# A change to a kernel

A Trainium2 kernel in Tile for eight cores. Each change is traced through the code before it is run; then its result is given, and at the end why.

## The inputs

From the reference program:

~~~python
kernel_name = 'mk_seq_preln_d1_jaxref_r8_8ba3ef'
~~~

The reference program's inputs, by name, type and shape, before any split over the cores:

~~~text
L0_attn_x: bfloat16 [4, 1024, 128]
L0_attn_Wq: bfloat16 [128, 128]
L0_attn_bq: bfloat16 [128]
L0_attn_Wk: bfloat16 [128, 128]
L0_attn_bk: bfloat16 [128]
L0_attn_Wv: bfloat16 [128, 128]
L0_attn_bv: bfloat16 [128]
L0_attn_Wo: bfloat16 [128, 128]
L0_attn_bo: bfloat16 [128]
L0_ffn_Wg: bfloat16 [128, 8]
L0_ffn_Ws1: bfloat16 [128, 256]
L0_ffn_Ws3: bfloat16 [128, 256]
L0_ffn_Ws2: bfloat16 [256, 128]
L0_ffn_We1: bfloat16 [8, 128, 256]
L0_ffn_We3: bfloat16 [8, 128, 256]
L0_ffn_We2: bfloat16 [8, 256, 128]
~~~

## The kernel

This version passes the check below.

~~~python
from contextlib import ExitStack
import ml_dtypes
import numpy as np
from concourse import bass, mybir
BF = mybir.dt.bfloat16
FH = mybir.dt.float16
F32 = mybir.dt.float32
ACT = mybir.ActivationFunctionType
ALU = mybir.AluOpType
ENG = mybir.EngineType
EPS = 1e-5
H, NS = 16, 4
SCALE = 1.0 / float(np.sqrt(8.0))
def input_shard_spec():
    return {"L0_attn_x": (("core_a", "core_b"), None, None)}
def kernel(tc, ins, outs):
    nc = tc.nc
    out = outs[0]
    x = ins["L0_attn_x"]
    par = nc.gpsimd.partition_id() & 1
    par_pe = {}
    k = np.arange(128)[:, None]
    i = np.arange(64)[None, :]
    masks = np.stack([np.where(k <= 2 * i + p, 1.0, 0.0) for p in range(2)], 0).astype(ml_dtypes.bfloat16)
    mask_d = nc.inline_tensor(masks, name="causal_masks")
    hm = np.zeros((128, H, 128), np.float16)
    for h in range(H):
        hm[8 * h : 8 * h + 8, h, :] = 1.0
    hm_d = nc.inline_tensor(hm, name="head_masks")
    eyes = np.stack([np.eye(128, dtype=ml_dtypes.bfloat16).view(np.float16), np.eye(128, dtype=np.float16)], 1)
    id_d = nc.inline_tensor(eyes, name="idents_bf_fh")
    with ExitStack() as st:
        cp = st.enter_context(tc.sbuf_pool(name="const", bufs=1))
        wk = st.enter_context(tc.sbuf_pool(name="work", bufs=2))
        pp = st.enter_context(tc.sbuf_pool(name="probs", bufs=10))
        sm = st.enter_context(tc.sbuf_pool(name="small", bufs=4))
        psS = st.enter_context(tc.psum_pool(name="psS", bufs=3))
        psA = st.enter_context(tc.psum_pool(name="psA", bufs=1))
        tl = st.enter_context(tc.sbuf_pool(name="tail", bufs=8))
        x4 = st.enter_context(tc.sbuf_pool(name="x2", bufs=NS))
        x_sb = cp.tile([128, 8, 128], BF, name="x_sb")
        xv = x[0].rearrange("(s p) d -> p s d", p=128)
        idents = cp.tile([128, 2, 128], FH, name="idents")
        ident, idh = idents[:, 0, :].bitcast(BF), idents[:, 1, :]
        wraw = cp.tile([128, 4, 128], BF, name="wraw")
        bqk = cp.tile([128, 2], BF, name="bqk")
        hmask = cp.tile([128, H, 128], FH, name="hmask")
        bvo = cp.tile([128, 2, 128], BF, name="bvo")
        cmask = cp.tile([128, 64], BF, name="cmask")
        xq = cp.tile([128, NS, 128], BF, name="xq")
        wg = cp.tile([128, 8], BF, name="wg")
        w1 = cp.tile([128, 9, 256], BF, name="w1")
        w3 = cp.tile([128, 9, 256], BF, name="w3")
        w2 = cp.tile([128, 9, 2, 128], BF, name="w2")
        def attn_in(nm):
            return ins["L0_attn_" + nm]
        def ffn_in(nm):
            return ins["L0_ffn_" + nm]
        nc.sync.dma_start(out=x_sb[:, 0:2, :], in_=xv[:, 0:2, :])
        nc.scalar.dma_start(out=idents[:], in_=id_d[:, :, :])
        nc.sync.dma_start(out=wraw[:, 0, :], in_=attn_in("Wq")[:, :])
        nc.scalar.dma_start(out=wraw[:, 1, :], in_=attn_in("Wk")[:, :])
        nc.sync.dma_start(out=x_sb[:, 2:4, :], in_=xv[:, 2:4, :])
        nc.sync.dma_start(out=bqk[:, 0:1], in_=attn_in("bq")[:, None])
        nc.sync.dma_start(out=hmask[:, 0:8, :], in_=hm_d[:, 0:8, :])
        nc.sync.dma_start(out=bqk[:, 1:2], in_=attn_in("bk")[:, None])
        nc.sync.dma_start(out=hmask[:, 8:16, :], in_=hm_d[:, 8:16, :])
        nc.sync.dma_start(out=wraw[:, 2, :], in_=attn_in("Wv")[:, :])
        nc.sync.dma_start(out=bvo[:, 0, :], in_=attn_in("bv")[None, :].to_broadcast([128, 128]))
        nc.sync.dma_start(out=x_sb[:, 4:8, :], in_=xv[:, 4:8, :])
        nc.sync.dma_start(out=wraw[:, 3, :], in_=attn_in("Wo")[:, :])
        nc.sync.dma_start(out=bvo[:, 1, :], in_=attn_in("bo")[None, :].to_broadcast([128, 128]))
        nc.sync.dma_start(out=wg[:], in_=ffn_in("Wg")[:, :])
        nc.sync.dma_start(out=w1[:, 8, :], in_=ffn_in("Ws1")[:, :])
        nc.sync.dma_start(out=w3[:, 8, :], in_=ffn_in("Ws3")[:, :])
        nc.sync.dma_start(out=w2[:, 8], in_=ffn_in("Ws2").rearrange("(c f) d -> f c d", f=128))
        nc.sync.dma_start(out=w1[:, 0:8, :], in_=ffn_in("We1").rearrange("e d f -> d e f"))
        nc.sync.dma_start(out=w3[:, 0:8, :], in_=ffn_in("We3").rearrange("e d f -> d e f"))
        for c in range(2):
            nc.sync.dma_start(out=w2[:, 0:8, c, :], in_=ffn_in("We2").rearrange("e (c f) d -> c f e d", f=128)[c])
        nhalf = cp.tile([128, 8], F32, name="nhalf")
        inv_e = cp.tile([128, 8], F32, name="inv_e")
        aall = cp.tile([128, NS, H, 8], FH, name="aall")
        vaug = cp.tile([128, 8, H, 9], BF, name="vaug")
        bqkf = cp.tile([128, 2], F32, name="bqkf")
        wT = cp.tile([128, 3, 128], BF, name="wT")
        woT = cp.tile([128, 128], FH, name="woT")
        epst = cp.tile([128, 1], F32, name="epst")
        xn = cp.tile([128, 8, 128], FH, name="xn")
        xT = cp.tile([128, 8, 128], FH, name="xT")
        kT = cp.tile([128, 8, 128], FH, name="kT")
        qm = [cp.tile([128, H, 128], FH, name=f"qm{j}") for j in range(NS)]
        mv = cp.tile([128, 8, 2], F32, name="mv")
        rstd = cp.tile([128, 8], F32, name="rstd")
        xb = cp.tile([128, NS, 128], F32, name="xb")
        osb = [cp.tile([128, 128], BF, name=f"osb{j}") for j in range(NS)]
        every = [cp.tile([128, 8, 128], BF, name=f"every{j}") for j in range(NS)]
        xTq = xT[:].rearrange("p s t -> p (s t)").rearrange("p (j i t) -> p j i t", j=NS, t=2)
        sched = ExitStack()
        sched.enter_context(tc.manual_schedule(engines={ENG.PE, ENG.Activation, ENG.DVE, ENG.Pool}))
        qs = {}
        def bn(src, mvt):
            stt = sm.tile([128, 6], F32, name="bnst")
            nc.vector.bn_stats(stt[:], src)
            nc.vector.bn_aggr(mvt, stt[:])
        sts = {}
        def p_stats1(j):
            sts[j] = sm.tile([128, 2, 6], F32, name="bnst2")
            for n in range(2):
                nc.vector.bn_stats(sts[j][:, n, :], x_sb[:, 2 * j + n, :])
        def p_stats2(j):
            for n in range(2):
                nc.vector.bn_aggr(mv[:, 2 * j + n, :], sts[j][:, n, :])
        def p_stats(j):
            p_stats1(j)
            p_stats2(j)
        def p_rstd_pool(j):
            sl = slice(2 * j, 2 * j + 2)
            ve = sm.tile([128, 2], F32, name="ve")
            nc.vector.tensor_scalar_add(ve[:], mv[:, sl, 1], EPS)
            nc.gpsimd.tensor_tensor(rstd[:, sl], ve[:], nhalf[:, 0:2], ALU.pow)
        def p_xn(j, eng):
            for s in (2 * j, 2 * j + 1):
                eng.tensor_scalar(xn[:, s, :], x_sb[:, s, :], mv[:, s, 0:1], rstd[:, s : s + 1], ALU.subtract, ALU.mult)
        def p_slot():
            return psA.tile([128, 512], F32, tag="misc", name="pro")
        def p_xT_mm(j, slot=None):
            pt = (p_slot() if slot is None else slot)[:, 0:128].bitcast(FH).rearrange("p (s t) -> p s t", s=2)
            for s in (2 * j, 2 * j + 1):
                nc.tensor.transpose(pt[:, s - 2 * j, :], xn[:, s, :], idh)
            return pt
        def p_xT_cp(j, pt):
            nc.vector.tensor_copy(xT[:, 2 * j : 2 * j + 2, :], pt)
        def p_qk_mm(j, slot=None):
            pk = (p_slot() if slot is None else slot)
            nc.tensor.matmul(pk[:, 0:128], wT[:, 0, :], xTq[:, j, :, bass.ds(par_pe[0], 1)], start=True, stop=True)
            nc.tensor.matmul(pk[:, 256:512], wT[:, 1, :], xT[:, 2 * j : 2 * j + 2, :], start=True, stop=True)
            return pk
        def p_qk_cp(j, pk):
            q = wk.tile([128, 128], FH, name="q")
            qs[j] = q
            nc.vector.tensor_scalar_add(q[:], pk[:, 0:128], bqkf[:, 0:1])
        def p_kT(j, pk, eng):
            kp = pk[:, 256:512].rearrange("p (s t) -> p s t", s=2)
            kt = kT[:, 2 * j : 2 * j + 2, :]
            if eng is nc.scalar:
                nc.scalar.activation(kt, kp, ACT.Identity, bias=bqkf[:, 1:2])
            else:
                eng.tensor_scalar_add(kt, kp, bqkf[:, 1:2])
        def p_qm(j, eng, h0, n):
            eng.tensor_tensor(qm[j][:, h0 : h0 + n, :], qs[j][:].unsqueeze(1).to_broadcast([128, n, 128]), hmask[:, h0 : h0 + n, :], ALU.mult)
        def p_v_mm(j, slot=None):
            pv_ = (p_slot() if slot is None else slot)[:, 256:512].rearrange("p (s t) -> p s t", s=2)
            for s in (2 * j, 2 * j + 1):
                nc.tensor.matmul(pv_[:, s - 2 * j, :], xT[:, s, :], wT[:, 2, :], start=True, stop=True)
            return pv_
        def p_v_cp(j, pv_):
            for s in (2 * j, 2 * j + 1):
                nc.vector.tensor_tensor(
                    vaug[:, s, :, 0:8],
                    pv_[:, s - 2 * j, :].rearrange("p (h d) -> p h d", h=H),
                    bvo[:, 0, :].rearrange("p (h d) -> p h d", h=H),
                    ALU.add,
                )
        def p_wT_mm(n, slot=None):
            pw = (p_slot() if slot is None else slot)[:, 128:192].bitcast(BF)
            nc.tensor.transpose(pw, wraw[:, n, :], ident)
            return pw
        def p_wT_cp(n, pw):
            nc.vector.tensor_copy(woT[:] if n == 3 else wT[:, n, :], pw)
        units = []
        for j in range(NS):
            order = [2 * j, 2 * j + 1] + list(range(2 * j))
            for kb in order:
                if kb == 2 * j + 1:
                    units.append((j, kb, list(range(16)), 64))
                else:
                    units.append((j, kb, list(range(8)), 0))
                    units.append((j, kb, list(range(8, 16)), 0))
        n_u = len(units)
        s_tiles, p_tiles, pv_t = {}, {}, {}
        last_of = {j: max(u for u in range(n_u) if units[u][0] == j) for j in range(NS)}
        pv_left = {j: sum(len(un[2]) for un in units if un[0] == j) for j in range(NS)}
        pv_first = {j: True for j in range(NS)}
        def e_qk(u):
            j, kb, heads, c0 = units[u]
            n = len(heads)
            s = psS.tile([128, 1024], F32, tag="S", name="S")
            s_tiles[u] = s
            for g in range(2):
                hs = heads[g * n // 2 : (g + 1) * n // 2]
                nc.tensor.matmul(
                    s[:, 512 * g : 512 * (g + 1)], kT[:, kb, :], qm[j][:, hs[0] : hs[-1] + 1, c0:128], start=True, stop=True
                )
        def e_exp(u):
            j, kb, heads, c0 = units[u]
            n, w = len(heads), 128 - c0
            p = pp.tile([128, n, w], BF, tag="P", name="P")
            p_tiles[u] = p
            nc.scalar.activation(p[:], s_tiles.pop(u)[:].rearrange("p (h q) -> p h q", h=n), ACT.Exp, scale=SCALE)
            if kb >= 2 * j:
                for g in range(0, n, 8):
                    ph = p[:, g : g + 8, 0:64]
                    nc.gpsimd.tensor_tensor(ph, ph, cmask[:].unsqueeze(1).to_broadcast([128, 8, 64]), ALU.mult)
        def e_pv(u):
            j, kb, heads, c0 = units[u]
            if j not in pv_t:
                pv_t[j] = psA.tile([128, H, 9], F32, tag="pv", name="pv")
            p = p_tiles.pop(u)
            for a, h in enumerate(heads):
                pv_left[j] -= 1
                nc.tensor.matmul(
                    pv_t[j][c0:128, h, :], p[:, a, :], vaug[:, kb, h, :], start=pv_first[j], stop=pv_left[j] == 0, skip_group_check=True
                )
                pv_first[j] = False
        x1s, x2Ts, ys = {}, {}, {}
        def normalise(j):
            pv = pv_t[j]
            rl = sm.tile([128, H], F32, name="rl")
            return [
                lambda: nc.vector.reciprocal(rl[:], pv[:, :, 8]),
                lambda: nc.vector.tensor_tensor(aall[:, j], pv[:, :, 0:8], rl[:].unsqueeze(2).to_broadcast([128, H, 8]), ALU.mult),
            ]
        gates = {}
        def e_gate(key):
            gates[key][0] -= 1
            if gates[key][0]:
                return
            _, pg, ex = gates.pop(key)
            nc.scalar.activation(ex[:], pg[:, :, 0:2], ACT.Exp, scale=-1.0)
        def g_slot_post(js, tag, last):
            n, j0 = len(js), js[0]
            def bank(shape, dt, name):
                return psA.tile(shape, dt, tag=tag, name=name)
            def small(shape, name):
                return sm.tile(shape, F32, name=name + str(n))
            yield []
            pt = bank([128, n, 128], FH, "pat")
            for i in range(n):
                nc.tensor.transpose(pt[:, i, :], aall[:, j0 + i].rearrange("p h d -> p (h d)"), idh)
            yield None
            aT = wk.tile([128, n, 128], FH, name=f"aT{n}")
            yield [lambda: nc.vector.tensor_copy(aT[:], pt[:])]
            po = bank([128, n, 128], F32, "po")
            for i in range(n):
                nc.tensor.matmul(po[:, i, :], aT[:, i, :], woT[:], start=True, stop=True)
            yield None
            x1 = tl.tile([128, n, 128], F32, name=f"x1_{n}")
            mv2 = small([128, n, 2], "mv2")
            stt = small([128, n, 6], "bnst")
            ve = small([128, n], "ve2")
            for i in range(n):
                x1s[j0 + i] = x1[:, i, :]
            yield (
                [lambda: nc.vector.tensor_tensor(x1[:], po[:], xb[:, j0 : j0 + n, :], ALU.add)]
                + [lambda i=i: nc.vector.bn_stats(stt[:, i, :], x1[:, i, :]) for i in range(n)]
                + [lambda i=i: nc.vector.bn_aggr(mv2[:, i, :], stt[:, i, :]) for i in range(n)]
                + [lambda: nc.vector.tensor_scalar_add(ve[:], mv2[:, :, 1], EPS)]
            )
            r2 = small([128, n], "r2")
            nc.gpsimd.tensor_tensor(r2[:], ve[:], nhalf[:, 0:n], ALU.pow)
            yield None
            if not last:
                yield []
                yield None
            xn2 = wk.tile([128, n, 128], FH, name=f"xn2_{n}")
            yield [
                lambda i=i: nc.vector.tensor_scalar(
                    xn2[:, i, :], x1[:, i, :], mv2[:, i, 0:1], r2[:, i : i + 1], ALU.subtract, ALU.mult
                )
                for i in range(n)
            ]
            pt2 = bank([128, n, 128], FH, "pt2")
            for i in range(n):
                nc.tensor.transpose(pt2[:, i, :], xn2[:, i, :], idh)
            yield None
            x2T = x4.tile([128, n, 9, 128], FH, name=f"x2T{n}")
            for i in range(n):
                x2Ts[j0 + i] = x2T[:, i]
            yield [lambda: nc.vector.tensor_copy(x2T[:, :, 8, :], pt2[:])]
            pg = bank([128, n, 8], F32, "pg")
            for i in range(n):
                nc.tensor.matmul(pg[:, i, :], x2T[:, i, 8, :], wg[:], start=True, stop=True)
            yield None
            ex = small([128, n, 2], "ex")
            m8 = small([128, n, 8], "m8")
            mt = small([128, n, 8], "mt")
            rest = small([128, n, 8], "rest")
            keep = small([128, n, 8], "keep")
            k0 = small([128, n, 8], "k0")
            k1 = small([128, n, 8], "k1")
            den = small([128, n], "den")
            rden = small([128, n], "rden")
            wgt = sm.tile([128, n, 8], FH, name=f"wgt{n}")
            lg = small([128, n, 8], "lg")
            def wide(t, c):
                return t[:, :, c : c + 1].to_broadcast([128, n, 8])
            first = [lambda: nc.vector.tensor_copy(lg[:], pg[:])]
            first += [lambda i=i: nc.vector.max(m8[:, i, :], lg[:, i, :]) for i in range(n)]
            if last:
                first.append(lambda: nc.gpsimd.tensor_tensor(ex[:, 0], inv_e[:, 0:2], m8[:, 0, 0:2], ALU.pow))
            else:
                gates[tag] = [2, m8, ex]
            first += [lambda: nc.vector.memset(mt[:, :, 2:8], 3.0e38), lambda: nc.vector.tensor_copy(mt[:, :, 0:2], m8[:, :, 0:2])]
            first += [lambda i=i: nc.vector.match_replace(rest[:, i, :], mt[:, i, :], lg[:, i, :], -3.0e38) for i in range(n)]
            first += [
                lambda: nc.vector.tensor_tensor(keep[:], lg[:], rest[:], ALU.is_gt),
                lambda: nc.vector.tensor_tensor(k0[:], lg[:], wide(m8, 0), ALU.is_equal),
                lambda: nc.vector.tensor_tensor(k0[:], k0[:], keep[:], ALU.mult),
                lambda: nc.vector.tensor_tensor(k1[:], keep[:], k0[:], ALU.subtract),
            ]
            yield first
            yield None
            if not last:
                yield []
                yield None
            ops = [
                lambda: nc.vector.tensor_scalar(ex[:], ex[:], 1.0e37, 1.0, ALU.min, ALU.add),
                lambda: nc.vector.tensor_tensor(den[:], ex[:, :, 0], ex[:, :, 1], ALU.add),
                lambda: nc.vector.tensor_tensor(k0[:], k0[:], wide(ex, 1), ALU.mult),
                lambda: nc.vector.tensor_tensor(k1[:], k1[:], wide(ex, 0), ALU.mult),
                lambda: nc.vector.reciprocal(rden[:], den[:]),
                lambda: nc.vector.tensor_tensor(k0[:], k0[:], k1[:], ALU.add),
                lambda: nc.vector.tensor_tensor(wgt[:], k0[:], rden[:].unsqueeze(2).to_broadcast([128, n, 8]), ALU.mult),
            ]
            xs = [wk.tile([128, 8, 128], FH, name=f"xs{i}") for i in range(n)]
            def scaled(i, c, eng):
                es = slice(4 * c, 4 * c + 4)
                eng.tensor_tensor(
                    xs[i][:, es, :],
                    xn2[:, i, :].unsqueeze(1).to_broadcast([128, 4, 128]),
                    wgt[:, i, es].unsqueeze(2).to_broadcast([128, 4, 128]),
                    ALU.mult,
                )
            def half(i, c, pt3):
                dst, src = x2T[:, i, 4 * c : 4 * c + 4, :], pt3[:, 4 * c : 4 * c + 4, :]
                if i == 2 or last and c == 1:
                    nc.scalar.copy(dst, src)
                else:
                    nc.vector.tensor_copy(dst, src)
            yield ops
            yield None
            yield [lambda c=c: scaled(0, c, nc.vector) for c in range(2)] + [
                lambda c=c: scaled(1, c, nc.gpsimd) for c in range(2) if n > 1
            ]
            for i in range(n):
                pt3 = bank([128, 8, 128], FH, "pt3")
                for e in range(8):
                    nc.tensor.transpose(pt3[:, e, :], xs[i][:, e, :], idh)
                yield None
                nxt = [lambda c=c: scaled(2, c, nc.vector) for c in range(2)] if i == 0 and n > 2 else []
                yield nxt + [lambda i=i, pt3=pt3, c=c: half(i, c, pt3) for c in range(2)]
            yield None
        def mm_h(o, j, e):
            for f in range(2):
                nc.tensor.matmul(o[:, f, :], w1[:, e, 128 * f : 128 * f + 128], x2Ts[j][:, 8, :], start=True, stop=True)
        def mm_g(o, j, e):
            for f in range(2):
                nc.tensor.matmul(o[:, f, :], w3[:, e, 128 * f : 128 * f + 128], x2Ts[j][:, e, :], start=True, stop=True)
        pairs = [(j, 8) for j in range(NS - 1)] + [(j, e) for j in range(NS - 1) for e in range(8)]
        pairs += [(NS - 1, 8)] + [(NS - 1, e) for e in range(8)]
        jobs = [pairs[i : i + 2] for i in range(0, len(pairs), 2)]
        j_tiles, j_silu, j_prod = {}, {}, {}
        y_left = {j: 9 for j in range(NS)}
        yall = []
        def f_hg(k):
            s = psS.tile([128, 2, 2, 2, 128], F32, tag="S", name="hgw")
            j_tiles[k] = s
            for n, (j, e) in enumerate(jobs[k]):
                mm_h(s[:, 0, n], j, e)
            for n, (j, e) in enumerate(jobs[k]):
                mm_g(s[:, 1, n], j, e)
        def f_silu(k):
            a = tl.tile([128, 2, 2, 128], BF, tag="tsilu", name="tsilu")
            j_silu[k] = a
            nc.scalar.activation(a[:], j_tiles[k][:, 0], ACT.Silu)
        def f_prod(k):
            b = tl.tile([128, 2, 2, 128], BF, tag="tprod", name="tprod")
            j_prod[k] = b
            nc.vector.tensor_tensor(b[:], j_tiles.pop(k)[:, 1], j_silu.pop(k)[:], ALU.mult)
        def f_y(k):
            fresh = not yall
            if fresh:
                yall.append(psA.tile([128, NS, 128], F32, tag="misc", name="yall"))
            b = j_prod.pop(k)
            for n, (j, e) in enumerate(jobs[k]):
                y_left[j] -= 1
                for f in range(2):
                    nc.tensor.matmul(
                        yall[0][:, j, :],
                        b[:, n, f, :],
                        w2[:, e, f, :],
                        start=fresh,
                        stop=f == 1 and not y_left[j],
                        skip_group_check=True,
                    )
                    fresh = False
        def f_out(k):
            for j, e in jobs[k]:
                if e == 7:
                    nc.vector.scalar_tensor_tensor(osb[j][:], yall[0][:, j, :], 1.0 / 3.0, x1s[j], ALU.mult, ALU.add)
                    send(j)
        def phase2():
            tail = [g_slot_post([NS - 1], "pv", True)]
            state["tail"] = "dve"
            n_j = len(jobs)
            for op in normalise(NS - 1):
                op()
            done_y = 0
            k = 0
            while done_y < n_j:
                chain = pe_phase("posts", posts)
                if state["posts"] == "dve" and posts:
                    chain = pe_phase("posts", posts)
                chain3 = pe_phase("tail", tail)
                if state["tail"] == "dve" and tail:
                    chain3 = pe_phase("tail", tail)
                if 2 <= k < n_j:
                    f_hg(k)
                if k < n_j:
                    f_silu(k)
                for op in chain3 + chain:
                    op()
                if k < n_j:
                    f_prod(k)
                if k >= 2 and not posts and done_y <= k - 2:
                    for _ in range(2):
                        if done_y <= k - 2 and done_y < n_j:
                            f_y(done_y)
                            f_out(done_y)
                            done_y += 1
                k += 1
        ov = out.rearrange("b (j p t) d -> j p b t d", j=NS, t=2)
        def send(j):
            inc = cc.remote_dma_broadcast_einops(every[j][:], osb[j][:], remote_sem=cc.sems[j], repeat="R p f -> S p R f")
            cc.wait_inc(cc.sems[j], inc, acquire=[every[j][:]])
            nc.sync.dma_start(out=ov[j], in_=every[j][:].rearrange("p (b t) d -> p b t d", t=2))
        cc = st.enter_context(tc.collective(replica_groups=[list(range(8))], shared_outs=[e[:] for e in every], sems=NS))
        warm = cp.tile([128, 512], FH, name="warm")
        nc.vector.memset(warm[:], 0.0)
        nc.vector.memset(epst[:], EPS)
        nc.gpsimd.memset(nhalf[:], -0.5)
        nc.gpsimd.memset(inv_e[:], float(np.exp(-1.0)))
        nc.gpsimd.dma_start(out=cmask[:], in_=mask_d[bass.ds(par, 1), :, :].rearrange("o k i -> (o k) i"))
        nc.gpsimd.tensor_copy(bqkf[:], bqk[:])
        wps = psA.tile([128, 512], F32, tag="pv", name="wps")
        def warm_up(n, w=512):
            for _ in range(n):
                nc.tensor.matmul(wps[:, 0:w], warm[:, 0:128], warm[:, 0:w], start=True, stop=True)
        warm_up(4)
        par_pe[0] = nc.tensor.partition_id() & 1
        p_stats(0)
        sd = sm.tile([128, 2], F32, name="sd")
        nc.scalar.activation(sd[:], mv[:, 0:2, 1], ACT.Sqrt, bias=epst[:])
        nc.vector.reciprocal(rstd[:, 0:2], sd[:])
        pw = psS.tile([128, 2, 128], BF, tag="S", name="pwqk")
        for n in range(2):
            nc.tensor.transpose(pw[:, n, :], wraw[:, n, :], ident)
        warm_up(3, 128)
        nc.scalar.copy(wT[:, 0:2, :], pw[:])
        nc.scalar.preload_act_table(ACT.Exp)
        p_xn(0, nc.vector)
        pt = p_xT_mm(0)
        warm_up(4, 128)
        p_xT_cp(0, pt)
        p_stats1(1)
        p_stats2(1)
        p_rstd_pool(1)
        nc.gpsimd.memset(vaug[:, :, :, 8:9], 1.0)
        nc.gpsimd.dma_start(
            out=xq[:], in_=x[0].rearrange("(j p t) d -> p j t d", p=128, t=2)[:, :, bass.ds(par, 1), :].rearrange("p j t d -> p j (t d)")
        )
        pk = p_qk_mm(0)
        warm_up(7, 128)
        p_qk_cp(0, pk)
        p_kT(0, pk, nc.scalar)
        p_qm(0, nc.vector, 0, 4)
        p_qm(0, nc.vector, 4, 4)
        e_qk(0)
        p_xn(1, nc.vector)
        pt = p_xT_mm(1)
        p_qm(0, nc.vector, 8, 8)
        e_qk(1)
        p_xT_cp(1, pt)
        pk1 = p_qk_mm(1)
        p_stats(2)
        p_rstd_pool(2)
        p_qk_cp(1, pk1)
        p_qm(1, nc.vector, 0, 4)
        p_qm(1, nc.vector, 4, 4)
        def g_prologue():
            yield []
            yield None
            yield [lambda: p_qm(1, nc.vector, 8, 8)]
            pw = p_wT_mm(2)
            yield None
            yield [lambda: p_wT_cp(2, pw), lambda: p_xn(2, nc.vector)]
            pvp0 = p_v_mm(0)
            yield None
            yield [lambda: p_v_cp(0, pvp0)]
            slot = p_slot()
            pt2 = p_xT_mm(2, slot)
            pvp1 = p_v_mm(1, slot)
            yield None
            yield [lambda: p_xT_cp(2, pt2), lambda: p_v_cp(1, pvp1)]
            pk2 = p_qk_mm(2)
            yield None
            yield [lambda: p_qk_cp(2, pk2), lambda: p_kT(2, pk2, nc.vector), lambda: p_stats1(3)]
            pw = p_wT_mm(3)
            yield None
            yield [lambda: p_qm(2, nc.vector, 0, 4), lambda: p_qm(2, nc.vector, 4, 4), lambda: p_stats2(3), lambda: p_rstd_pool(3)]
            yield None
            yield [lambda: p_wT_cp(3, pw), lambda: p_qm(2, nc.vector, 8, 8)]
            pvp2 = p_v_mm(2)
            yield None
            yield [lambda: p_v_cp(2, pvp2), lambda: p_xn(3, nc.vector)]
            pt3 = p_xT_mm(3)
            yield None
            yield [lambda: p_xT_cp(3, pt3)]
            pk3 = p_qk_mm(3)
            yield None
            yield [lambda: p_qk_cp(3, pk3), lambda: p_kT(3, pk3, nc.vector)]
            pvp3 = p_v_mm(3)
            yield None
            yield [lambda: p_qm(3, nc.vector, 0, 4), lambda: p_qm(3, nc.vector, 4, 4)]
            yield None
            nc.gpsimd.tensor_tensor(xb[:], xq[:], bvo[:, 1, :].unsqueeze(1).to_broadcast([128, NS, 128]), ALU.add)
            yield [lambda: p_v_cp(3, pvp3), lambda: p_qm(3, nc.vector, 8, 8)]
            yield None
        def resume(queue):
            while queue:
                r = next(queue[0], "end")
                if r != "end":
                    return r
                queue.pop(0)
            return None
        def weave(streams):
            streams = [list(x) for x in streams if x]
            while streams:
                for x in streams:
                    x.pop(0)()
                streams = [x for x in streams if x]
        pros, posts = [g_prologue()], []
        pend_pv, fin = [], []
        state = {"pros": "dve", "posts": "dve"}
        def pe_phase(name, queue):
            if state[name] == "pe" and queue:
                resume(queue)
                state[name] = "dve"
                return []
            if queue:
                r = resume(queue)
                if queue:
                    state[name] = "pe"
                return r or []
            return []
        for u in range(n_u):
            e_exp(u)
            if u == 1:
                p_kT(1, pk1, nc.scalar)
            for key in list(gates):
                e_gate(key)
            if u + 2 < n_u:
                e_qk(u + 2)
            streams = [normalise(j) for j in fin]
            if NS - 2 in fin:
                posts.append(g_slot_post(list(range(NS - 1)), "misc", False))
            fin = []
            post_ops = pe_phase("posts", posts)
            if state["posts"] == "dve" and posts:
                post_ops = pe_phase("posts", posts)
            pro_ops = pe_phase("pros", pros)
            if state["pros"] == "dve" and pros:
                pro_ops = pe_phase("pros", pros)
            weave([[f for x in streams for f in x]])
            weave([pro_ops])
            weave([post_ops])
            fresh = any(w >= 0 and units[w][0] != units[u][0] for w in (u - 1, u - 2))
            pend_pv.append((u + (4 if fresh else 3 if u < 3 else 2), u))
            for dl, v in sorted(pend_pv):
                if dl <= u:
                    e_pv(v)
                    pend_pv.remove((dl, v))
                    if pv_left[units[v][0]] == 0 and units[v][0] < NS - 1:
                        fin.append(units[v][0])
            if u == n_u - 2:
                f_hg(0)
        nc.scalar.preload_act_table_set("silu_and_others")
        for dl, v in sorted(pend_pv):
            e_pv(v)
        f_hg(1)
        phase2()
        sched.close()
~~~

## The check

Each version is built for the chip and then run in the instruction-level simulator with its race detector on. The run must end, and the outputs must be finite and agree with the reference within bounds. A version can fail by a data race, a semaphore race, a deadlock, NaN or inf, wrong values, a read of memory that it has not written, or a refusal by the build. The simulator fills memory that was never written with NaN and refuses most reads of bytes that still belong to an earlier tile. Tile gives a tile its slot at its first write; tiles of one tag take their slots in the order in which the code first writes them, while other ready work may be reordered; a deadlock over slots is found when the kernel is built. The race detector takes semaphore waits and drains, with what follows from them, as order. Queue order serves between TensorE's matmuls and transposes, except in the row-tile case below; on another engine it does not order a compute instruction's write after an earlier compute instruction's read, whatever the distance. It also counts as data races, when nothing orders them, two engines on one PSUM bank and 32-partition quadrant, reads included; two matmuls from different row tiles of one tiling mode into one bank and quadrant; and two Pool instructions in which different Q7 cores both read or both write the same 16 partitions, the cores being counted from each operand's start partition. A wait on an engine's compute instruction covers its earlier compute instructions. Most reads of SBUF or PSUM bytes last written under another tensor's name are refused, padding included.

## Change 1, to the kernel above

~~~diff
--- before.py
+++ after.py
@@ -221,7 +221,7 @@
                 lambda: nc.vector.reciprocal(rl[:], pv[:, :, 8]),
                 lambda: nc.vector.tensor_tensor(aall[:, j], pv[:, :, 0:8], rl[:].unsqueeze(2).to_broadcast([128, H, 8]), ALU.mult),
             ]
-        gates = {}
+        gates, wlast = {}, []
         def e_gate(key):
             gates[key][0] -= 1
             if gates[key][0]:
@@ -291,7 +291,7 @@
             k1 = small([128, n, 8], "k1")
             den = small([128, n], "den")
             rden = small([128, n], "rden")
-            wgt = sm.tile([128, n, 8], FH, name=f"wgt{n}")
+            wgt = sm.tile([128, n, 8], F32 if last else FH, name=f"wgt{n}")
             lg = small([128, n, 8], "lg")
             def wide(t, c):
                 return t[:, :, c : c + 1].to_broadcast([128, n, 8])
@@ -317,12 +317,18 @@
             ops = [
                 lambda: nc.vector.tensor_scalar(ex[:], ex[:], 1.0e37, 1.0, ALU.min, ALU.add),
                 lambda: nc.vector.tensor_tensor(den[:], ex[:, :, 0], ex[:, :, 1], ALU.add),
+                *([lambda: nc.vector.tensor_scalar_mul(den[:], den[:], 3.0)] if last else []),
                 lambda: nc.vector.tensor_tensor(k0[:], k0[:], wide(ex, 1), ALU.mult),
                 lambda: nc.vector.tensor_tensor(k1[:], k1[:], wide(ex, 0), ALU.mult),
                 lambda: nc.vector.reciprocal(rden[:], den[:]),
                 lambda: nc.vector.tensor_tensor(k0[:], k0[:], k1[:], ALU.add),
                 lambda: nc.vector.tensor_tensor(wgt[:], k0[:], rden[:].unsqueeze(2).to_broadcast([128, n, 8]), ALU.mult),
             ]
+            if last:
+                wlast.append(wgt)
+                yield ops
+                yield None
+                return
             xs = [wk.tile([128, 8, 128], FH, name=f"xs{i}") for i in range(n)]
             def scaled(i, c, eng):
                 es = slice(4 * c, 4 * c + 4)
@@ -334,22 +340,18 @@
                 )
             def half(i, c, pt3):
                 dst, src = x2T[:, i, 4 * c : 4 * c + 4, :], pt3[:, 4 * c : 4 * c + 4, :]
-                if i == 2 or last and c == 1:
-                    nc.scalar.copy(dst, src)
-                else:
-                    nc.vector.tensor_copy(dst, src)
+                nc.vector.tensor_copy(dst, src)
             yield ops
             yield None
             yield [lambda c=c: scaled(0, c, nc.vector) for c in range(2)] + [
-                lambda c=c: scaled(1, c, nc.gpsimd) for c in range(2) if n > 1
+                lambda i=i, c=c: scaled(i, c, nc.gpsimd) for i in range(1, n) for c in range(2)
             ]
             for i in range(n):
                 pt3 = bank([128, 8, 128], FH, "pt3")
                 for e in range(8):
                     nc.tensor.transpose(pt3[:, e, :], xs[i][:, e, :], idh)
                 yield None
-                nxt = [lambda c=c: scaled(2, c, nc.vector) for c in range(2)] if i == 0 and n > 2 else []
-                yield nxt + [lambda i=i, pt3=pt3, c=c: half(i, c, pt3) for c in range(2)]
+                yield [lambda i=i, pt3=pt3, c=c: half(i, c, pt3) for c in range(2)]
             yield None
         def mm_h(o, j, e):
             for f in range(2):
@@ -361,8 +363,6 @@
         pairs += [(NS - 1, 8)] + [(NS - 1, e) for e in range(8)]
         jobs = [pairs[i : i + 2] for i in range(0, len(pairs), 2)]
         j_tiles, j_silu, j_prod = {}, {}, {}
-        y_left = {j: 9 for j in range(NS)}
-        yall = []
         def f_hg(k):
             s = psS.tile([128, 2, 2, 2, 128], F32, tag="S", name="hgw")
             j_tiles[k] = s
@@ -377,29 +377,57 @@
         def f_prod(k):
             b = tl.tile([128, 2, 2, 128], BF, tag="tprod", name="tprod")
             j_prod[k] = b
-            nc.vector.tensor_tensor(b[:], j_tiles.pop(k)[:, 1], j_silu.pop(k)[:], ALU.mult)
+            if k in on_pool:
+                gs = tl.tile([128, 2, 2, 128], BF, tag="tgate", name="tgate")
+                nc.scalar.copy(gs[:], j_tiles.pop(k)[:, 1])
+                nc.gpsimd.tensor_tensor(b[:], gs[:], j_silu.pop(k)[:], ALU.mult)
+            else:
+                nc.vector.tensor_tensor(b[:], j_tiles.pop(k)[:, 1], j_silu.pop(k)[:], ALU.mult)
+        def y_at(j, e):
+            if j < NS - 1 or e == 8:
+                if "all" not in y_t:
+                    y_t["all"] = psA.tile([128, NS, 128], F32, tag="misc", name="yall")
+                return "all", y_t["all"][:, j, :]
+            key = e // 4
+            if key not in y_t:
+                y_t[key] = (psS.tile([128, 8, 128], F32, tag="S", name="ylast") if key else psA.tile([128, 4, 128], F32, tag="pv", name="ylast"))
+            return key, y_t[key][:, e % 4, :]
         def f_y(k):
-            fresh = not yall
-            if fresh:
-                yall.append(psA.tile([128, NS, 128], F32, tag="misc", name="yall"))
             b = j_prod.pop(k)
             for n, (j, e) in enumerate(jobs[k]):
-                y_left[j] -= 1
+                key, dst = y_at(j, e)
+                y_left[key] -= 1
                 for f in range(2):
                     nc.tensor.matmul(
-                        yall[0][:, j, :],
+                        dst,
                         b[:, n, f, :],
                         w2[:, e, f, :],
-                        start=fresh,
-                        stop=f == 1 and not y_left[j],
+                        start=key not in y_open,
+                        stop=f == 1 and not y_left[key],
                         skip_group_check=True,
                     )
-                    fresh = False
+                    y_open.add(key)
+        acc = {}
         def f_out(k):
             for j, e in jobs[k]:
-                if e == 7:
-                    nc.vector.scalar_tensor_tensor(osb[j][:], yall[0][:, j, :], 1.0 / 3.0, x1s[j], ALU.mult, ALU.add)
+                if j < NS - 1 and e == 7:
+                    nc.vector.scalar_tensor_tensor(osb[j][:], y_t["all"][:, j, :], 1.0 / 3.0, x1s[j], ALU.mult, ALU.add)
                     send(j)
+                elif j == NS - 1:
+                    src = y_at(j, e)[1]
+                    prev = x1s[j] if e == 8 else acc[0][:]
+                    sc = 1.0 / 3.0 if e == 8 else wlast[0][:, 0, e : e + 1]
+                    if e == 7:
+                        dst = osb[j]
+                    else:
+                        dst = tl.tile([128, 128], F32, tag="acc", name="acc")
+                    acc[0] = dst
+                    nc.vector.scalar_tensor_tensor(dst[:], src, sc, prev, ALU.mult, ALU.add)
+                    if e == 7:
+                        send(j)
+        y_t, y_open = {}, set()
+        y_left = {"all": sum(j < NS - 1 or e == 8 for j, e in pairs), 0: 4, 1: 4}
+        on_pool = {4, 6, 8, 10, 12, 14}
         def phase2():
             tail = [g_slot_post([NS - 1], "pv", True)]
             state["tail"] = "dve"
@@ -409,26 +437,27 @@
             done_y = 0
             k = 0
             while done_y < n_j:
-                chain = pe_phase("posts", posts)
-                if state["posts"] == "dve" and posts:
-                    chain = pe_phase("posts", posts)
+                chain = []
                 chain3 = pe_phase("tail", tail)
                 if state["tail"] == "dve" and tail:
                     chain3 = pe_phase("tail", tail)
                 if 2 <= k < n_j:
                     f_hg(k)
+                if k in (1, 3, 5) or k > 5:
+                    chain = pe_phase("posts", posts)
+                    if state["posts"] == "dve" and posts:
+                        chain = pe_phase("posts", posts)
                 if k < n_j:
                     f_silu(k)
                 for op in chain3 + chain:
                     op()
                 if k < n_j:
                     f_prod(k)
-                if k >= 2 and not posts and done_y <= k - 2:
-                    for _ in range(2):
-                        if done_y <= k - 2 and done_y < n_j:
-                            f_y(done_y)
-                            f_out(done_y)
-                            done_y += 1
+                for _ in range(2):
+                    if not posts and done_y < n_j and done_y <= k - (3 if done_y in on_pool and k < n_j else 2):
+                        f_y(done_y)
+                        f_out(done_y)
+                        done_y += 1
                 k += 1
         ov = out.rearrange("b (j p t) d -> j p b t d", j=NS, t=2)
         def send(j):
@@ -588,6 +617,10 @@
         nc.scalar.preload_act_table_set("silu_and_others")
         for dl, v in sorted(pend_pv):
             e_pv(v)
+            if v == n_u - 2:
+                pe_phase("posts", posts)
         f_hg(1)
+        for op in pe_phase("posts", posts):
+            op()
         phase2()
         sched.close()
~~~

### Trace

1. Hunks in order.
- `gates, wlast = {}, []`: a new Python list.
- `wgt`: float32 for the tail generator (tag `wgt1`), fp16 otherwise.
- Generator tail: for `last`, `den` is multiplied by 3, `wgt` goes into `wlast`, and the generator returns before `xs`, `scaled`, `half` and the `pt3` transposes.
- `half` always on VectorE; `scaled` for i = 1 and 2 on Pool.
- The old `y_left` and `yall` are removed.
- `f_prod`: for k in `on_pool`, ScalarE copies to `tgate` and Pool multiplies.
- `y_at`, `f_y`, `f_out`: PSUM tiles `all` (tag misc), key 0 (tag pv), key 1 (tag S), and `acc` tiles.
- `phase2`: new times for posts and for `f_y`.
- End: two extra `pe_phase("posts", posts)` calls around `e_pv` and `f_hg(1)`.

2. Units and posts. Unit counts per j are 3, 7, 11 and 15, so n_u = 36. Unit 20 ends j = 2 and its PV runs at u = 22, so posts is appended at u = 23. Trips: u=23 `[]`; 24 transposes and aT; 25 po and x1; 26 r2 and `[]`; 27 xn2; 28 pt2 and copy; 29 pg and `first`; 30 `[]`; 31 `ops`; 32 `scaled`; 33, 34, 35 the three pt3 trips. State is then "pe".

3. Does the discarded result in `if v == n_u - 2: pe_phase("posts", posts)` lose VectorE work? Units 34 and 35 are due at 36 and 37, so both remain and the call happens once. State "pe" makes it resume to the last `yield None`, and that branch returns `[]`. Nothing is lost. The call after `f_hg(1)` exhausts the generator and pops it. Posts is empty before `phase2`.

4. Can `scaled` for i = 2 on Pool come after its reader? It is emitted at u = 32 and `xs[2]` is transposed at u = 35. The operands `xn2`, `wgt` and `xs` are in SBUF, as Pool needs. Closed by the tile dependency on `xs[2]`.

5. Tail generator: k=0 `[]`; k=1 transposes and aT; k=2 po and x1; k=3 r2 and xn2; k=4 pt2 and the copy to `x2T[:, :, 8, :]`; k=5 pg and `first`; k=6 `yield None`, then `wlast.append(wgt)` and `ops`; k=7 `yield None`, then the return ends it. `wlast[0]` therefore exists long before `f_out(14)`, and `wgt` is written at k = 6.

6. Jobs. `pairs` has 3 + 24 + 9 = 36 entries, so 18 jobs. Job 13 is (2,7),(3,8); job 14 is (3,0),(3,1); 15 is e 2,3; 16 is e 4,5; 17 is e 6,7. `y_left["all"]` is 27 + 1 = 28, matching 27 pairs with j < 3 plus (3,8). Keys 0 and 1 take four pairs each.

7. PSUM. `psS` holds 3 × 4 KiB (six banks), and misc and pv one bank each: eight banks. `ylast` key 1 is `[128, 8, 128]` float32, 4096 bytes, the same size as a slot; indices `e % 4` stay in its first bank. Does its slot deadlock? It is first written in `f_y(16)`, which needs k ≥ 18, after `f_hg(17)` was issued. The three slots then belong to hgw 15, 16 and 17, and hgw 15 was last read in `f_prod(15)`. It frees without anything from `ylast`. Key 0 on pv follows `pg`, whose last reader is the `lg` copy at k = 5. `all` on misc follows the last pt3, copied at u = 35. No cycle.

8. Start flags. Each key opens once with `start=key not in y_open`. The first write into `all` clears the whole bank's bits; later columns find a clear bit and overwrite, as the PSUM page of the Trainium skill describes for groups on disjoint columns. Keys 0 and 1 are in other banks, so none clears another. `f_out` for j = 0 now reads before the bank's only `stop`; that page says `last_mm` has no effect and that a synchronised partial read is allowed. Whether a builder check objects is not shown.

9. `f_prod` on Pool: `gs` is copied out of PSUM by ScalarE, and Pool reads `gs` and the silu tile, both SBUF. Legal. `acc` has eight allocations (e = 8, then 0 to 6) in eight buffers; its growth of 4 KiB plus 8 KiB for `tgate` is small. The scalar operand `wlast[0][:, 0, e : e + 1]` is a float32 `[128, 1]`. Only one PSUM tensor is read per instruction.

10. Arithmetic: with y_e unscaled, out = x1 + y_8/3 + sum of wgt_e·y_e, with wgt_e carrying 1/3 through `den`. Sound, if the gate matmuls for j = 3 use the unscaled activation.

11. What do those matmuls read? `mm_g` lies between two hunks. The hunk from old line 334 spans 22 lines, so it ends at 355 inside `mm_h`; the next starts at 361. `mm_g` is unchanged: `nc.tensor.matmul(o[:, f, :], w3[:, e, 128 * f : 128 * f + 128], x2Ts[j][:, e, :], ...)`. For job 14, j = 3 and e = 0, it reads `x2Ts[3][:, 0, :]`.

12. Who writes `x2Ts[3][:, 0:8]`? The tile is `x2T`, `[128, 1, 9, 128]`, name `x2T1`. Its writers were the copy into index 8 and `half`, into `4 * c : 4 * c + 4`. The new branch `if last: ... return` precedes `half`, so only index 8 is written. The posts generator writes another tag, `x2T3`. `x2T1` is allocated only once, and no earlier tile of this tag fills the slot.

13. Reached on every schedule? The tile has its slot from the write of index 8 at k = 4, so the build is not blocked by a missing slot. `f_hg(14)` then streams never-written fp16 as the moving operand for e = 0, 1, and jobs 15 to 17 do so for e = 2 to 7. The shared pair (3,8) reads index 8 and is fine. The unwritten bytes are NaN in the simulator.

14. Weighing. The slot orders, Pool operands, flags and discarded phase result close. The fault is certain: the removed writes to planes 0 to 7 of the last block's `x2T` still have a reader in `mm_g`. It is met first as a read of memory never written, with NaN as its visible effect; the early partial-sum read in step 8 is only possible. The forecast is a never-written read at `f_hg(14)`.

Verdict before the run: it reads memory that it has not written, or goes out of bounds (chance of passing: 3 in 100).

### Result

The version read memory that it had not written, or went out of bounds.

~~~text
concourse.bass_interp.WorkerFailure: Worker process crashed during simulation: 1 (exit code 1), 8 (exit code 1)
Worker 1 raised RuntimeError: Attempt to read data for sbuf tensor x2T1_1064 (id: 134) accessed memory that's uninitialized
(The other workers' errors are in this exception's `raised`, and on stderr.)
~~~

## Trying a fix

Steps 11 to 13 found it. `x2T1_1064` is the tail generator's `x2T`, with n = 1: worker 1's read is that of `mm_g` on `x2Ts[3][:, e, :]`, first possible in `f_hg(14)`. The repair must give it the unscaled plane 8, since `wlast` already weights those experts.

~~~diff
--- before.py
+++ after.py
@@ -359,5 +359,5 @@
         def mm_g(o, j, e):
             for f in range(2):
-                nc.tensor.matmul(o[:, f, :], w3[:, e, 128 * f : 128 * f + 128], x2Ts[j][:, e, :], start=True, stop=True)
+                nc.tensor.matmul(o[:, f, :], w3[:, e, 128 * f : 128 * f + 128], x2Ts[j][:, 8 if j == NS - 1 else e, :], start=True, stop=True)
         pairs = [(j, 8) for j in range(NS - 1)] + [(j, e) for j in range(NS - 1) for e in range(8)]
         pairs += [(NS - 1, 8)] + [(NS - 1, e) for e in range(8)]
~~~

For j = 3 both products now read plane 8, written at k = 4, ten rounds before `f_hg(14)`; planes 0 to 7 have no reader left. Weights and the 1/3 enter once, through `wlast`. No tile or slot is added. Left to show are faults after job 14: the reads between matmuls of the `ylast` groups. The early read of `all` in `f_out(5)` lies before that point on VectorE, so the remaining risk is small. Chance of passing: 89 in 100.

The patched version passed the check.

The pass confirms that the `mm_g` read was the fault and that nothing later in this run fails. It does not single out a hunk of the change, and the patched version was not run on a chip. The patch cures the fault: job 14 onward reads the written plane 8. It adds no tile and no instruction and gives up no part of the change.

## Why change 1 failed

The deciding rule comes from the check's text: memory that the version has not written may as a rule not be read. Before the change the unchanged `mm_g` line was protected by `half` in the tail generator, which filled planes 0 to 7.

Plane 8 gives the right values because the gate product is linear in its operand: `wlast[0][:, 0, e : e + 1]`, with `den` tripled, applies the routing weight and the third in `f_out`.

A chip would be harmed too (not run): by the code, the last block's gate products for experts 0 to 7 would be formed from whatever those SBUF bytes held, and what came of them would be sent out through `osb[3]`.

The trace in hindsight. The forecast before the first run was right, by the right cause. Step 12 decided it, pairing the early `return` with the unchanged `mm_g` found in step 11. Recounted and holding: 36 units, posts appended at u = 23, 18 jobs, `y_left["all"]` = 28, eight PSUM banks, eight `acc` allocations.

Step 14 is false in "with NaN as its visible effect": the visible effect was the RuntimeError at the read, with no NaN reported.

Step 8 left open whether a builder check objects to reading `y_t["all"]` before its only `stop`. The patched version keeps this pattern, so the build and simulator accept it. The slot orders of step 7 and the Pool operands of step 9 stand there as well.

To carry over. When a change drops a block that fills a tile, as here where a scale factor moved from an operand to the output, list every reader of that tile, including helpers outside the diff's hunks, and check which planes still have a writer.
